# A change to a kernel

A Trainium2 kernel in raw Bass. Each change is traced through the code before it is run; then its result is given, and at the end why.

## The inputs

From the reference program:

~~~python
kernel_name = 'mk_gnn_preln_d1_gnn_r32_a22cc9'
_drawn_inputs = setup_inputs
def setup_inputs(seed: int=0):
    np.random.seed(seed)
    _w = jnp.asarray
    def _rec_inputs():
        import jax
        import jax.numpy as jnp
        _gk = jax.random.key(seed)
        x = -0.000202 + 1 * jax.random.normal(jax.random.fold_in(_gk, 1), (50000, 128), jnp.float32)
        src = jax.random.randint(jax.random.fold_in(_gk, 2), (25000,), 0, 50000, jnp.int32)
        dst = jnp.minimum((50000 * jax.random.uniform(jax.random.fold_in(_gk, 3), (25000,)) ** 2.0).astype(jnp.int32), 49999)
        _o = jnp.argsort(dst, stable=True)
        src = src[_o]
        dst = dst[_o]
        edge_weight = jax.random.uniform(jax.random.fold_in(_gk, 12), (25000,), jnp.float32, 0.0, 0.999998)
        return (x, src, dst, edge_weight)
    x, src, dst, edge_weight = _rec_inputs()
    def _L0_gnn_setup():
        import jax, jax.numpy as jnp
        import numpy as np
        N, E, H = (50000, 25000, 128)
        LN_EPS = 1e-05
        def layer_norm(x, gamma, beta):
            mu = jnp.mean(x, axis=-1, keepdims=True)
            var = jnp.mean((x - mu) ** 2, axis=-1, keepdims=True)
            return (x - mu) * jax.lax.rsqrt(var + LN_EPS) * gamma + beta
        key = jax.random.key(seed)
        ks = jax.random.split(key, 8)
        sc = 1.0 / np.sqrt(2 * H)
        return {'x': jax.random.normal(ks[0], (N, H), dtype=jnp.float32), 'edge_index': jax.random.randint(ks[1], (2, E), 0, N, dtype=jnp.int64), 'edge_weights': jax.random.uniform(ks[2], (E,), dtype=jnp.float32), 'msg_w': jax.random.normal(ks[3], (2 * H, H), dtype=jnp.float32) * sc, 'msg_b': jnp.zeros((H,), jnp.float32), 'msg_g': jnp.ones((H,), jnp.float32), 'msg_beta': jnp.zeros((H,), jnp.float32), 'upd_w': jax.random.normal(ks[4], (2 * H, H), dtype=jnp.float32) * sc, 'upd_b': jnp.zeros((H,), jnp.float32), 'upd_g': jnp.ones((H,), jnp.float32), 'upd_beta': jnp.zeros((H,), jnp.float32), 'gate_w': jax.random.normal(ks[5], (H, 1), dtype=jnp.float32) / np.sqrt(H), 'gate_b': jnp.zeros((1,), jnp.float32)}
    _L0_gnn_all = _L0_gnn_setup()
    _L0_gnn_in = {k: v for k, v in _L0_gnn_all.items() if k in ('msg_w', 'msg_b', 'msg_g', 'msg_beta', 'upd_w', 'upd_b', 'upd_g', 'upd_beta', 'gate_w', 'gate_b')}
    del _L0_gnn_all
    return {'x': x, 'src': src, 'dst': dst, 'edge_weight': edge_weight, 'L0_gnn_msg_w': _L0_gnn_in['msg_w'], 'L0_gnn_msg_b': _L0_gnn_in['msg_b'], 'L0_gnn_msg_g': _L0_gnn_in['msg_g'], 'L0_gnn_msg_beta': _L0_gnn_in['msg_beta'], 'L0_gnn_upd_w': _L0_gnn_in['upd_w'], 'L0_gnn_upd_b': _L0_gnn_in['upd_b'], 'L0_gnn_upd_g': _L0_gnn_in['upd_g'], 'L0_gnn_upd_beta': _L0_gnn_in['upd_beta'], 'L0_gnn_gate_w': _L0_gnn_in['gate_w'], 'L0_gnn_gate_b': _L0_gnn_in['gate_b']}
def setup_inputs(seed=0):
    import zlib
    import numpy as np
    out = dict(_drawn_inputs(seed))
    spreads = {'L0_gnn_msg_b': (0.0, 0.659),
     'L0_gnn_msg_g': (1.0, 0.6),
     'L0_gnn_msg_beta': (0.0, 0.8),
     'L0_gnn_upd_b': (0.0, 0.1),
     'L0_gnn_upd_g': (1.0, 0.2),
     'L0_gnn_upd_beta': (0.0, 0.276)}
    factors = {}
    for name, (base, spread) in spreads.items():
        noise = np.random.default_rng([zlib.crc32(name.encode()), seed]).standard_normal(out[name].shape)
        drawn = base * np.exp(spread * noise) if base else spread * noise
        out[name] = jnp.asarray(drawn.astype(out[name].dtype))
    for name, factor in factors.items():
        out[name] = (out[name] * factor).astype(out[name].dtype)
    return out
~~~

## The kernel

This version passes the check below. Parts that the changes do not touch are left out, as marked.

~~~python
from contextlib import ExitStack
import concourse.bass as bass
from concourse import mybir
N, E, H = 50000, 25000, 128
P = 128
G = 4
NG = -(-N // (P * G))
LAST_BASE = N - P * G
J = 196
EG = J // G
EPAD = P * J
FULL = E // J
REST = E - FULL * J
# ... lines 14 to 30 stand in the diff
class Group:
    def __init__(self, at, turn=None, un=0, bases=None):
        self.at, self.turn, self.un, self.bases = at, turn, un, bases
    def back(self, k):
        return Group(self.at - k, self.turn, self.un, self.bases)
    def times(self, c, d=0):
        return c * self.at + d if self.turn is None else self.turn * (c * self.un) + (c * self.at + d)
    def rounds(self, c, d=0, ring=4):
        a = c * (self.at // ring) + d
        return a if self.turn is None else self.turn * (c * self.un // ring) + a
class Steps:
# ... lines 42 to 45 left out
    def mark(self, ins):
        self.n += 1
        assert self.n <= self.per
# ... lines 49 to 51 left out
    def after(self, eng, g, n=None):
        eng.wait_ge(self.sem, g.times(self.per, self.per if n is None else n))
def run_steps(eng, step, n_groups, skew, lead, un, first=0, beside=None, until=None):
    turns = ((n_groups - 1 if until is None else until) - lead) // un
    stop = lead + turns * un
    for s in range(first, lead):
        step(Group(s))
    with eng.Fori(0, turns) as i:
        bases = {}
        for u in range(un):
            step(Group(lead + u, i, un, bases))
    for s in range(stop, n_groups + skew):
        step(Group(s))
        if beside is not None and s >= n_groups:
            beside(Group(s - n_groups))
def straight_steps(step, n_groups, skew, first, beside=None):
    for s in range(first, n_groups + skew):
# ... lines 69 to 74 stand in the diff
    return g.turn is not None or g.at >= n
def build(nc, x, src, dst, edge_weight, msg_w, msg_b, msg_g, msg_beta, upd_w, upd_b, upd_g, upd_beta,
          gate_w, gate_b, out):
    ctx = ExitStack()
    nc.disable_value_cache = True
    with ctx:
        def sb(name, shape, dt=f32):
            return ctx.enter_context(nc.sbuf_tensor(name, shape, dt))
        def sem(name):
            return ctx.enter_context(nc.semaphore(name))
# ... lines 85 to 97 left out
        acc = sb("acc", [P, 4, G, H])
        at_ = sb("at", [P, 2, G * H])
        xload = sb("xload", [P, XS, G, H])
# ... lines 101 to 104 left out
        be_msg = sb("be_msg", [P, H])
# ... lines 106 to 120 left out
        mv = sb("mv", [P, 4, 16, 2])
# ... lines 122 to 135 left out
        src_i = sb("src_i", [P, J], i32)
        cont_wb = sb("cont_wb", [P, 2 * J])
        dst_i = cont_wb[:, 0:J].bitcast(i32)
        w_f = cont_wb[:, J:2 * J]
        gidx = sb("gidx", [P, J], i32)
        sidx = sb("sidx", [P, J], i32)
# ... lines 142 to 145 left out
        prep = acc[:, :, :, :].rearrange("p a b c -> p (a b c)")
        def pre(i, n=J):
            return prep[:, i * (J + 4):i * (J + 4) + n]
        ones_j, run_f, run_b, is_last, cnt, viol, dst_f, is_first, ok = (pre(i) for i in range(9))
        cont = pre(9, J + 1)
# ... lines 151 to 157 left out
        h_dst = xload
        TAIL_SLOT = EG - RING
# ... lines 160 to 164 left out
        spare = ring[:, EPAD:EPAD + 5 * J + 8].bitcast(i32)
        rank_i = spare[:, 0:J]
        rec = spare[:, J:5 * J]
        stage_r, stage_e = spare[:, 5 * J:5 * J + 1], spare[:, 5 * J + 4:5 * J + 8]
        pt = ctx.enter_context(nc.psum_tensor("pt", [P, 2, G * H], f32))
        pm = ctx.enter_context(nc.psum_tensor("pm", [P, G, H], f32))
        pa = ctx.enter_context(nc.psum_tensor("pa", [P, G * H], f32))
        py = ctx.enter_context(nc.psum_tensor("py", [P, 2, G, 2 * H], f32))
# ... lines 173 to 188 left out
        s_x = [sem(f"x_loaded{i}") for i in range(XS)]
# ... lines 190 to 218 left out
        ed = stages("edge", {**common, "stats": 4, "h": 2, "ht": 1, "flip": 2,
                             "gamma_m": 1,
                             "gate": 2,
                             "rest": 1,
                             "msgw": 1,
                             "sum": G,
# ... lines 225 to 230 left out
        def slot(g, part, n=G):
            a = (g.at % RING) * 2 * G * H + part * G * H
            return rows4(ring[:, a:a + n * H])
        def one_mark(L, eng, g, ins):
            L.begin(eng, g)
            L.mark(ins)
        def row_stats(L, g, rows, at):
            for m in range(rows.shape[1]):
                last = nc.vector.bn_stats(st[:, g.at % 4, at + m, :], rows[:, m, :])
            return last
        def aggregate(L, g, n):
            for m in range(n):
                last = nc.vector.bn_aggr(mv[:, (g.at + 1) % 4, m, :], st[:, g.at % 4, m, :])
# ... lines 244 to 263 left out
        def minus_mean(dve, d, g, n, factor=-1.0):
            d["rstd"].after(dve, g.back(-1))
            s4 = (g.at + 1) % 4
            one_mark(d["nb"], dve, g, nc.vector.scalar_tensor_tensor(
                nb[:, s4, 0:n], mv[:, s4, 0:n, 0], factor, rs[:, s4, 0:n], ALU.mult, ALU.mult))
        def h_rows(g, dest, rows, at):
            s4 = (g.at + 1) % 4
            for m in range(rows.shape[1]):
                last = nc.scalar.activation(dest[:, m, :], rows[:, m, :], ACT.Relu, bias=nb[:, s4, at + m:at + m + 1],
                                            scale=rs[:, s4, at + m:at + m + 1])
            return last
        def squares(prod, slot, at, n=G, j=0, scale=float(H) ** -0.5):
            for k in range(n):
                last = nc.scalar.activation(junk[:, j, k, :], prod[:, k, 0:H], ACT.Square, scale=scale,
                                            accum_out=mv[:, slot, at + k, 1:2])
            return last
        def post(act, d, g, slot, at, n=G, scale=float(H) ** -0.5):
            d["upd"].after(act, g)
            squares(py[:, g.at % 2], slot, at, n, 0, scale)
            one_mark(d["post"], act, g, nc.scalar.activation(ge[:, g.at % 2, 0:n], py[:, g.at % 2, 0:n, H], ACT.Exp,
                                                             scale=-1.0))
        def gates(act, g, which):
            L, b = ed["gate"], g.at % 4
            if which == 0:
                ed["post"].after(act, g)
                L.begin(act, g)
                L.mark(nc.scalar.activation(e1[:, b, :], ge[:, g.at % 2, :], ACT.Ln, bias=1.0))
            else:
                L.wait()
                L.mark(nc.scalar.activation(gt[:, b, :], e1[:, b, :], ACT.Exp, scale=-1.0))
        def gated_relu(act, d, g, n=G, first=0, done=True):
            if first == 0:
                d["beta"].after(act, g)
            for k in range(first, n):
                last = nc.scalar.activation(t_buf[:, g.at % 4, k, :], t_buf[:, g.at % 4, k, :], ACT.Relu,
                                            scale=gt[:, g.at % 4, k:k + 1])
            if done:
                one_mark(d["relu"], act, g, last)
        def gain(dve, d, g, which, n=G):
# ... lines 303 to 313 left out
        def mix_row(g, k, h, xr, dest):
            return nc.vector.scalar_tensor_tensor(dest[:, k, :], h[:, k, :], omg[:, g.at % 4, k:k + 1], xr[:, k, :],
                                                  ALU.mult, ALU.add)
        def over_rows(v, n=G):
            return v[:, :].unsqueeze(1).to_broadcast([P, n, H])
        def by_std(t, prod, slot, at, row, op=ALU.mult, n=G, before_last=None):
            for k in range(n):
                if k == n - 1 and before_last is not None:
                    before_last()
                last = nc.vector.scalar_tensor_tensor(t[:, k, :], prod[:, k, 0:H], rs[:, slot, at + k:at + k + 1],
                                                      row[:, :], ALU.mult, op)
            return last
# ... lines 326 to 334 left out
        def _(sp):
            sp.wait_ge(s_memset, 1)
            def edge_column(dest, a, landed):
                for lo, hi in ((0, WIDE), (WIDE, FULL)):
                    sp.dma_start(dest[lo:hi, :], a[lo * J:hi * J].rearrange("(p j) -> p j", j=J)).then_inc(landed, 16)
# ... lines 340 to 348 left out
            def node_step(s):
                if live(s, NG):
                    if beyond(s, XS):
                        nd["mix"].after(sp, s.back(XS))
                    sp.dma_start(xload[:, s.at % XS], rows(x, s)).then_inc(s_x[s.at % XS], 16)
# ... lines 354 to 360 left out
                if s.turn is not None and s.at in (lead + 1, lead + 5):
                    i = (s.at - lead) // 4
                    sp.wait_ge(s_bounced[i], s.turn * (G * 16) + G * 16)
                    sp.dma_start(staged_dram[bass.ds(s.turn * (2 * P) + i * P, P), :], bounce[i]).then_inc(s_staged[i], 16)
# ... lines 365 to 374 left out
            def edge_step(g):
                ed["sum"].after(sp, g)
                c = g.times(G)
                v = sums_v[:, c:c + G, :] if g.turn is None else sums_v[:, bass.ds(c, G), :]
                sp.dma_start(v, acc[:, g.at % 4]).then_inc(s_sums[g.at % 4], 16)
                i = g.at - 3 - (DIRECT - RING)
                if g.turn is None and 0 <= i < STAGED:
                    q = i + DIRECT
                    ed["mix"].after(sp, Group(q - RING))
# ... lines 384 to 387 left out
                    sp.dma_start(slot(Group(q), 1), staged_dram[i * P:(i + 1) * P, :].rearrange("p (k h) -> p k h", k=G)
                                 ).then_inc(s_reload[i % 4], 16)
            run_steps(sp, edge_step, EG, 0, DIRECT - RING + 3 + STAGED, 4)
            for i in range(4):
                sp.wait_ge(s_st[i], 16 * len(range(i, NG, 4)))
                sp.wait_ge(s_sums[i], 16 * len(range(i, EG, 4)))
                sp.wait_ge(s_scat[i], 16 * G * len(range(i, EG, 4)))
            sp.wait_ge(s_to, 16)
        @block.gpsimd
        def _(pool):
# ... lines 398 to 400 left out
            nc.gpsimd.iota(tidx[:, 2:3], [[0, 1]], base=0, channel_multiplier=J).then_inc(s_const, 1)
            pool.wait_ge(s_const, 1)
            nc.gpsimd.affine_select(out=ident[:, :], in_=ones[:, :], compare_op=ALU.is_equal, fill=0.0, base=0,
# ... lines 404 to 408 left out
            pool.wait_ge(s_prep, FLAG)
            unordered = pool.value_load(flag_i[0:1, 0:1], min_val=0, max_val=1)
            with pool.If(unordered > 0):
# ... lines 412 to 414 left out
                with pool.Fori(0, J) as t:
# ... lines 416 to 424 left out
                pool.dma_start(rec[:, :], sorted_dram.rearrange("(p j) c -> p (j c)", j=J)).then_inc(s_back, 16)
# ... lines 426 to 428 left out
            if_tail = dict(bounds_check=pool.to_reg(N - 1), oob_is_err=False)
            def gather(dest, rows, idx, s):
                pool.indirect_dma_start(out=dest, out_offset=None, in_=rows,
                                        in_offset=bass.IndirectOffsetOnAxis(ap=idx, axis=0),
                                        **(if_tail if rows is x else {})).then_inc(s, 16)
# ... lines 434 to 436 left out
            def gather_src(g, k):
# ... lines 438 to 440 left out
                gather(slot(Group(g), 0)[:, k, :], x, src_i[:, c:c + 1], s_gsrc[g % 4])
            def gather_dst(g, k):
# ... lines 443 to 445 left out
                gather(slot(Group(g), 1)[:, k, :], x, gidx[:, c:c + 1], s_gdst[g % 4])
            pool.wait_ge(s_prep, BORDERS2)
# ... lines 448 to 451 left out
            pool.wait_ge(s_prep, TARGETS)
# ... lines 453 to 455 left out
            for g in range(NG):
                if 30 <= g < 30 + 4 * STAGED:
# ... lines 458 to 461 left out
                    gather(bounce[i % 2][:, k * H:(k + 1) * H], x, gidx[:, c:c + 1], s_bounced[i % 2])
# ... lines 463 to 467 left out
                nd["mix"].after(pool, Group(g))
            assert done == len(prefetch) and bounced == STAGED * G
            for g in range(AHEAD):
                ed["h"].after(pool, Group(g), 1)
                for k in range(G):
                    gather_src(g + RING, k)
            refills = [(part, g, k) for g in range(RING, EG)
                       for part in (((gather_src,) if g >= RING + AHEAD else ()) + ((gather_dst,) if g < DIRECT else ()))
# ... lines 476 to 478 left out
            pool.wait_ge(s_prep, INDICES)
            refilled = 0
            for g in range(EG):
                if g == EG - 2:
                    for i in range(4):
# ... lines 484 to 490 stand in the diff
                upto = min(len(refills), (g + 1) * len(refills) // REFILLED + 1)
                for part, q, k in refills[refilled:upto]:
                    if k == 0 and part is gather_src:
                        ed["h"].after(pool, Group(q - RING), 1)
                    elif k == 0:
                        ed["mix"].after(pool, Group(q - RING))
                    assert q - RING <= g + (AHEAD if part is gather_src else 0)
# ... lines 498 to 505 left out
        def _(dve):
            prep_n = [0]
            def link(ins):
                prep_n[0] += 1
                ins.then_inc(s_prep, 1)
                dve.wait_ge(s_prep, prep_n[0])
# ... lines 512 to 514 left out
            nc.vector.memset(cont[:, :], 0.0)
            nc.vector.memset(mv[:, :, :, :], 1.0)
            link(nc.vector.memset(ones_j, 1.0))
            dve.wait_ge(s_dst, 3 * 16)
            dve.wait_ge(s_const, 2)
            def node_rows(s):
                g = s.back(4)
                fin, new = live(g, NG), live(s, NG)
                if fin:
                    gain(dve, nd, g, 0)
                if new:
                    dve.wait_ge(s_x[s.at % XS], s.rounds(16, 16, XS))
                    L = nd["stats"]
                    row_stats(L, s, xload[:, s.at % XS, 0:1], 0)
                if fin:
                    gain(dve, nd, g, 1)
                if new:
                    row_stats(L, s, xload[:, s.at % XS, 1:2], 1)
                if fin:
                    gain(dve, nd, g, 2)
                if live(s.back(1), NG):
                    minus_mean(dve, nd, s.back(1), G)
                if new:
                    L.begin(dve, s)
                    L.mark(row_stats(L, s, xload[:, s.at % XS, 2:4], 2))
                if fin:
                    if beyond(g, 4):
                        dve.wait_ge(s_st[g.at % 4], g.rounds(16))
                    nd["rstd"].after(dve, s)
                    one_mark(nd["gamma"], dve, g, by_std(t_buf[:, g.at % 4], py[:, g.at % 2], s.at % 4, G, g_upd, ALU.mult, G,
                                                         L.wait if new else None))
                elif new:
# ... lines 547 to 549 left out
                if fin:
                    nd["gain"].after(dve, g)
                    for k in range(G):
                        last = mix_row(g, k, hrow[:, g.at % 4], xload[:, g.at % XS], o[:, g.at % 4])
                    one_mark(nd["mix"], dve, g, last)
# ... lines 555 to 562 left out
            def border_columns():
                link(nc.vector.tensor_copy(dst_f, dst_i[:, :]))
                nc.vector.tensor_scalar(dbf, ones[:, :], dst_f[:, 0:1], None, ALU.mult)
                link(nc.vector.tensor_scalar(dbl, ones[:, :], dst_f[:, J - 1:J], None, ALU.mult))
            border_columns()
            assert prep_n[0] == BORDERS1, prep_n
            nc.vector.tensor_tensor(viol[:, 0:J - 1], dst_f[:, 0:J - 1], dst_f[:, 1:J], ALU.is_gt)
            link(nc.vector.memset(viol[:, J - 1:J], 0.0))
            link(nc.vector.reduce_sum(col[:, 0:1], viol, AX.X))
            dve.wait_ge(s_prep_pe, 1)
            link(nc.vector.scalar_tensor_tensor(scr, pm[:, 0, :], dst_f[:, J - 1:J], below[:, :],
                                                ALU.is_lt, ALU.mult, accum_out=col[:, 1:2]))
            link(nc.vector.tensor_tensor(col[:, 2:3], col[:, 0:1], col[:, 1:2], ALU.add))
            assert prep_n[0] == VIOLATIONS, prep_n
            dve.wait_ge(s_prep_pe, 2)
            link(nc.vector.tensor_scalar(flag_i[0:1, 0:1], pm[0:1, 2, 0:1], 1.0, None, ALU.min))
            assert prep_n[0] == FLAG, prep_n
            unordered = dve.value_load(flag_i[0:1, 0:1], min_val=0, max_val=1)
            with dve.If(unordered > 0):
                fall = [0]
                def flink(ins, n=None):
                    fall[0] += 1
                    ins.then_inc(s_fall, 1)
                    dve.wait_ge(s_fall, fall[0] if n is None else n)
                nc.vector.memset(keys[:, E:EPAD], float(NO_NODE))
# ... lines 588 to 590 left out
                key_cols = keys[:, :].rearrange("p (q j) -> p q j", j=J)
                half = EPAD // 2
                with dve.Fori(0, J) as t:
                    d = dst_f[:, bass.ds(t, 1)]
                    for m in range(2):
                        nc.vector.tensor_scalar(smaller[:, m * half:(m + 1) * half], keys[:, m * half:(m + 1) * half], d, None,
                                                ALU.is_lt, ALU.add, accum_out=col[:, 4 + m:5 + m])
                    nc.vector.scalar_tensor_tensor(scr, key_cols[:, :, bass.ds(t, 1)].rearrange("p q a -> p (q a)"), d,
                                                   above[:, :], ALU.is_equal, ALU.mult,
# ... lines 600 to 603 left out
                    nc.vector.tensor_tensor(col[:, 7:8], col[:, 4:5], col[:, 5:6], ALU.add).then_inc(s_fall, 1)
                    dve.wait_ge(s_fall, t * 3 + 3)
                    nc.vector.tensor_tensor(rank_i[:, bass.ds(t, 1)], col[:, 7:8], col[:, 6:7],
                                            ALU.add).then_inc(s_fall, 1)
# ... lines 608 to 613 left out
                dve.wait_ge(s_back, 16)
                nc.vector.tensor_copy(src_i[:, :], rec_v[:, :, 0])
                nc.vector.tensor_copy(dst_i[:, :], rec_v[:, :, 1])
                nc.vector.tensor_copy(w_f[:, :], rec_v[:, :, 2].bitcast(f32)).then_inc(s_rank, 1)
                dve.wait_ge(s_rank, 2)
# ... lines 619 to 624 stand in the diff
            nc.vector.scalar_tensor_tensor(size_col[:, :], size_col[:, :], -1.0, size_col[:, :], ALU.mult, ALU.max)
            link(nc.vector.reduce_sum(wmean[:, :], w_all[:, :, :], AX.X))
            nc.vector.tensor_scalar(size_col[:, :], size_col[:, :], TINY, None, ALU.max)
            nc.vector.tensor_scalar(sign[:, :], sign[:, :], -1.0, None, ALU.add)
            nc.vector.tensor_scalar(bias_sum[0:1, :], bias_sum[0:1, :], 1.0 / H, None, ALU.mult)
            link(nc.vector.tensor_scalar(wmean[:, :], wmean[:, :], 1.0 / H, None, ALU.mult))
            nc.vector.scalar_tensor_tensor(bias[0:1, 0, 0:H], bias[0:1, 0, 0:H], bias_sum[0:1, 0:1], sign[0:1, :],
                                           ALU.subtract, ALU.mult)
            link(nc.vector.tensor_scalar(bias[0:1, 0, H:2 * H], bias[0:1, 0, H:2 * H], bias_sum[0:1, 1:2], None,
                                         ALU.subtract))
            nc.vector.tensor_scalar(w_u1[:, 0:H], w_all[:, 2, :], wmean[:, 2:3], None, ALU.subtract)
            link(nc.vector.tensor_copy(bias_b[0:1, 0, :], bias[0:1, 0, :]))
            link(nc.vector.tensor_tensor(bias[0:1, 1, :], bias[0:1, 0, :], bias_b[0:1, 0, :], ALU.subtract))
            link(nc.vector.tensor_copy(bias_b[0:1, 1, :], bias[0:1, 1, :]))
            link(nc.vector.tensor_tensor(bias[0:1, 2, :], bias[0:1, 1, :], bias_b[0:1, 1, :], ALU.subtract))
# ... lines 640 to 653 stand in the diff
            node_step(Group(2))
            nc.vector.tensor_copy(col[:, 9:10], run_f[:, J - 1:J])
            link(nc.vector.reduce_sum(col[:, 10:11], is_first, AX.X))
            dve.wait_ge(s_prep_pe, 3)
            nc.vector.scalar_tensor_tensor(carry_m[:, :], pm[:, 0, :], dst_f[:, J - 1:J], below[:, :],
                                           ALU.is_equal, ALU.mult)
            link(nc.vector.scalar_tensor_tensor(m2, pm[:, 1, :], dst_f[:, 0:1], above[:, :],
                                                ALU.is_equal, ALU.mult))
            assert prep_n[0] == MATRICES, prep_n
            link(nc.vector.tensor_tensor(cnt, run_f, run_b, ALU.add))
            node_step(Group(3))
            dve.wait_ge(s_prep_pe, 4)
            link(nc.vector.tensor_copy(col[:, 12:14], pm[:, 2, 0:2]))
# ... lines 667 to 669 left out
                                               ALU.subtract, ALU.mult)
            link(nc.vector.tensor_scalar(w_all[:, 3, :], w_all[:, 3, :], wmean[:, 3:4], size_col[:, :],
                                         ALU.subtract, ALU.mult))
            link(nc.vector.tensor_scalar(sizes, sizes, TINY, None, ALU.max))
            link(nc.vector.reciprocal(sizes, sizes))
# ... lines 675 to 701 stand in the diff
                    ed["rstd"].after(dve, s)
                    one_mark(ed["gamma"], dve, g, by_std(t_buf[:, g.at % 4], py[:, g.at % 2], s.at % 4, 3 * G, g_upd))
                    beta(dve, ed, g, t_buf[:, g.at % 4], be_upd)
                if new:
                    L.begin(dve, s)
# ... lines 707 to 710 left out
                    L.mark(row_stats(L, s, slot(s, 1), G))
                if live(q, EG):
                    weights = cont_wb[:, q.at * 2 * G + G:(q.at + 1) * 2 * G]
                    ed["gamma_m"].after(dve, q)
                    one_mark(ed["msgw"], dve, q, nc.vector.scalar_tensor_tensor(
                        acc[:, q.at % 4], acc[:, q.at % 4], 0.0, weights.unsqueeze(2).to_broadcast([P, G, H]),
                        ALU.max, ALU.mult))
                if node is not None:
                    node_sum(node)
                if fin:
                    ed["rest"].after(dve, g)
                    if beyond(g, 4):
                        dve.wait_ge(s_scat[g.at % 4], g.rounds(16 * G))
# ... lines 724 to 747 stand in the diff
                if s.turn is None and s.at == 0:
                    link(nc.vector.scalar_tensor_tensor(cnt, is_first, col[:, 12:13], cnt, ALU.mult, ALU.add))
                    nc.vector.tensor_scalar(col[:, 14:15], col[:, 12:13], 0.0, None, ALU.is_gt)
                    nc.vector.tensor_scalar(col[:, 15:16], col[:, 13:14], 0.0, None, ALU.is_gt)
                    link(nc.vector.scalar_tensor_tensor(cnt, is_last, col[:, 13:14], cnt, ALU.mult, ALU.add))
                    nc.vector.tensor_scalar(col[:, 16:17], col[:, 10:11], float(J), None, ALU.is_equal)
                    link(nc.vector.tensor_scalar(cnt, cnt, -1.0, None, ALU.add))
                elif s.turn is None and s.at == 1:
                    link(nc.vector.reciprocal(cnt, cnt))
                    nc.vector.tensor_scalar(ok[:, 0:J - 1], cont[:, 1:J], -1.0, 1.0, ALU.mult, ALU.add)
                    nc.vector.tensor_scalar(ok[:, J - 1:J], col[:, 15:16], -1.0, 1.0, ALU.mult, ALU.add)
                    nc.vector.tensor_tensor(col[:, 17:18], col[:, 16:17], col[:, 15:16], ALU.mult)
                    nc.vector.tensor_scalar(is_first, is_first, col[:, 14:15], None, ALU.mult)
                    link(nc.vector.tensor_tensor(cnt, cnt, w_f[:, :], ALU.mult))
                elif s.turn is None and s.at == 2:
                    cw_v = cont_wb[:, :].rearrange("p (g a k) -> p g a k", a=2, k=G)
                    nc.vector.tensor_copy(cw_v[:, :, 0, :], cont[:, 0:J].rearrange("p (g k) -> p g k", k=G))
# ... lines 765 to 777 stand in the diff
                    nc.vector.tensor_copy(tidx[:, 0:1], dst_f[:, 0:1])
                    link(nc.vector.scalar_tensor_tensor(tidx[:, 2:3], col[:, 10:11], -1.0, tidx[:, 2:3], ALU.add, ALU.add))
                    assert prep_n[0] == INDICES, prep_n
            run_steps(dve, node_step, NG, 0, 9, 8, first=4)
            for s in range(6):
                edge_step(Group(s), Group(NG + s))
            z = Group(0)
            tx, th = tail_x.unsqueeze(1), tail_h.unsqueeze(1)
            def tail_step(s):
                L = tl["stats"]
# ... lines 788 to 791 left out
                elif s.at == 2:
                    L.wait()
                    L.mark(nc.vector.bn_aggr(tail_mv[:, 0, :], tail_st[:, :]))
                elif s.at == 4:
                    tl["rstd"].after(dve, z)
                    one_mark(tl["nb"], dve, z, nc.vector.scalar_tensor_tensor(
                        tail_nb[:, :], tail_mv[:, 0, 0:1], -1.0, tail_rs[:, 0:1], ALU.mult, ALU.mult))
            straight_steps(edge_step, EG, 8, 6, tail_step)
            tl["msg"].after(dve, z)
            dve.wait_ge(s_tf, 16)
            one_mark(tl["sum"], dve, z, nc.vector.tensor_tensor(tail_a, pm[:, 0, :], tail_f, ALU.add))
# ... lines 803 to 805 left out
            one_mark(tl["mix"], dve, z, mix_row(z, 0, th, tx, tail_o.unsqueeze(1)))
            ed["final"].after(dve, Group(EG - 1))
            dve.wait_ge(tl["rstd"].sem, 2)
            one_mark(tl["gamma"], dve, z, nc.vector.scalar_tensor_tensor(
# ... lines 810 to 813 left out
        def _(act):
# ... lines 815 to 820 left out
            for dest, a in ((g_msg, msg_g), (be_msg, msg_beta), (g_upd, upd_g), (be_upd, upd_beta)):
# ... lines 822 to 824 left out
            act.wait_ge(s_prep, BORDERS1)
            def evacuate(d, g, dest, source, func, stage, flip):
                d[flip].after(act, g)
                one_mark(d[stage], act, g, nc.scalar.activation(dest, source, func))
            def node_step(s):
                r = s.back(6)
                if live(r, NG):
                    gated_relu(act, nd, r, 1, done=False)
                if live(s.back(1), NG):
                    nd["stats"].after(act, s.back(1))
                if live(s.back(4), NG):
                    nd["post"].after(act, s.back(4))
# ... lines 837 to 841 left out
                if live(g, NG):
                    evacuate(nd, g, ht_dst[:, g.at % 4, :], pt[:, g.at % 2, :], ACT.Copy, "ht", "flip")
                if not filling:
                    rstds(act, nd, s, 2 * G)
                if live(r, NG):
                    gated_relu(act, nd, r, first=1)
                node_h(s)
                node_post(s)
            def node_h(s):
                g = s.back(1)
                if live(g, NG):
                    nd["nb"].after(act, g)
                    one_mark(nd["h"], act, g, h_rows(g, hrow[:, g.at % 4], xload[:, g.at % XS], 0))
            def node_post(s):
# ... lines 856 to 867 stand in the diff
                    if live(node.back(1), NG):
                        nd["stats"].after(act, node.back(1))
# ... lines 870 to 876 stand in the diff
                        for b in range(2):
                            act.wait_ge(s_staged[b], 16 * STAGED // 2)
                    nc.scalar.activation(ht_src[:, g.at % 2, :], pt[:, 0, :], ACT.Copy)
                    ed["flip"].after(act, g)
                    one_mark(ed["ht"], act, g, nc.scalar.activation(ht_dst[:, (g.at + NG) % 4, :], pt[:, 1, :], ACT.Copy))
                if node is not None:
                    n = node.back(2)
                    if live(n, NG):
# ... lines 885 to 896 stand in the diff
                    H_.begin(act, g)
# ... lines 898 to 917 stand in the diff
            z = Group(0)
            def tail_std(n):
                nc.scalar.activation(tail_ln[:, n:n + 1], tail_mv[:, n, 1:2], ACT.Ln, bias=eps_col[:, :]
                                     ).then_inc(tl["ln"].sem, 1)
                act.wait_ge(tl["ln"].sem, n + 1)
                nc.scalar.activation(tail_rs[:, n:n + 1], tail_ln[:, n:n + 1], ACT.Exp, scale=-0.5
                                     ).then_inc(tl["rstd"].sem, 1)
            def tail_step(s):
                if s.at == 3:
                    tl["stats"].after(act, z)
                    tail_std(0)
                elif s.at == 5:
                    tl["nb"].after(act, z)
                    one_mark(tl["h"], act, z, nc.scalar.activation(tail_h, tail_x, ACT.Relu, bias=tail_nb[:, :],
                                                                   scale=tail_rs[:, 0:1]))
            straight_steps(edge_step, EG, 7, 6, tail_step)
            evacuate(tl, z, ht_dst[:, 0, 0:H], pt[:, 0, 0:H], ACT.Copy, "ht", "flip")
            evacuate(tl, z, at_[:, 1, 0:H], pa[:, 0:H], ACT.Copy, "at", "aflip")
            tl["upd"].after(act, z)
            nc.scalar.activation(junk[:, 0, 0, :], py[:, 0, 0, 0:H], ACT.Square, scale=float(H) ** -0.5,
                                 accum_out=tail_mv[:, 1, 1:2])
            one_mark(tl["post"], act, z, nc.scalar.activation(ge[:, 0, 0:1], py[:, 0, 0:1, H], ACT.Exp, scale=-1.0))
            tl["post"].after(act, z)
            tail_std(1)
            gated_relu(act, tl, z, 1)
        @block.tensor
        def _(pe):
            def flip(dest, rows):
                for k in range(rows.shape[1]):
                    last = nc.tensor.transpose(dest[:, k * H:(k + 1) * H], rows[:, k, :], ident[:, :])
                return last
# ... lines 949 to 955 left out
            pe.wait_ge(s_prep, BORDERS1)
            spread(pm[:, 0, :], dbf).then_inc(s_prep_pe, 1)
            pe.wait_ge(s_prep, VIOLATIONS)
            nc.tensor.matmul(pm[0:1, 2, 0:1], col[:, 2:3], ones[:, 0:1], start=True, stop=True).then_inc(s_prep_pe, 1)
            pe.wait_ge(s_prep, BORDERS2)
            spread(pm[:, 0, :], dbf)
            spread(pm[:, 1, :], dbl).then_inc(s_prep_pe, 1)
            def node_step(s):
                g = s.back(1)
                if live(g, NG):
                    nd["h"].after(pe, g)
                    one_mark(nd["flip"], pe, g, flip(pt[:, g.at % 2, :], hrow[:, g.at % 4]))
                g = s.back(2)
                if live(g, NG):
# ... lines 970 to 972 left out
                    for k in range(0, G, 2):
                        put_bias(py[:, g.at % 2, k:k + 2, 0:H + 1], H, 2 * H + 1)
                    for k in range(G):
                        last = nc.tensor.matmul(py[:, g.at % 2, k, 0:H + 1], ht_dst[:, g.at % 4, k * H:(k + 1) * H],
# ... lines 977 to 987 stand in the diff
                        ed["gamma_m"].after(pe, g.back(1))
                    if g.turn is None and g.at == 0:
                        pe.wait_ge(s_prep, MESSAGE_W)
                    put_bias(pm[:, :, :], 0, H)
                    for k in range(G):
                        nc.tensor.matmul(pm[:, k, :], ht_src[:, g.at % 2, k * H:(k + 1) * H], w_all[:, 0, :],
                                         start=False, stop=False)
# ... lines 995 to 1005 stand in the diff
                    else:
                        nd["gamma"].after(pe, Group(NG - 1))
                    ed["at"].after(pe, g)
                    for k in range(0, G, 2):
                        put_bias(py[:, g.at % 2, k:k + 2, 0:H + 1], H, 2 * H + 1)
                    for k in range(G):
                        nc.tensor.matmul(py[:, g.at % 2, k, 0:H], at_[:, g.at % 2, k * H:(k + 1) * H], w_all[:, 3, :],
                                         start=False, stop=False)
# ... lines 1014 to 1020 stand in the diff
                    ed["flip"].n = 1
                    ed["flip"].mark(flip(pt[:, 1, :], h_dst[:, (g.at + NG) % XS]))
            node_step(Group(0))
            node_step(Group(1))
            pe.wait_ge(s_prep, MATRICES)
            nc.tensor.matmul(pm[:, 2, 0:1], carry_m[:, :], col[:, 9:10], start=True, stop=True)
            nc.tensor.matmul(pm[:, 2, 1:2], m2, col[:, 10:11], start=True, stop=True).then_inc(s_prep_pe, 1)
            pe.wait_ge(s_b3, 16)
            pe.wait_ge(s_prep, WEIGHTS)
            run_steps(pe, node_step, NG, 2, 9, 8, first=2, beside=edge_step)
            straight_steps(edge_step, EG, 5, 2)
            z = Group(0)
            nc.tensor.matmul(pm[:, 0, :], carry_m[:, :], acc[:, (EG - 1) % 4, G - 1, :], start=True, stop=True
                             ).then_inc(tl["msg"].sem, 1)
            tl["h"].after(pe, z)
            nc.tensor.transpose(pt[:, 0, 0:H], tail_h, ident[:, :]).then_inc(tl["flip"].sem, 1)
# ... lines 1037 to 1046 left out
def kernel(**inputs):
# ... lines 1048 to 1056 left out
    out = nc.dram_tensor("out", (N, H), f32, kind="ExternalOutput").ap()
# ... lines 1058 to 1060 left out
~~~

## The check

Each version is built for the chip and then run in the instruction-level simulator with its race detector on. The run must end, and the outputs must be finite and agree with the reference within bounds. A version can fail by a data race, a semaphore race, a deadlock, NaN or inf, wrong values, a read of memory that it has not written, or a refusal by the build. The simulator fills memory that was never written with NaN and refuses most reads of bytes that still belong to an earlier tile.

## Change 1, to the kernel above

~~~diff
--- before.py
+++ after.py
@@ -14,17 +14,18 @@
 WIDE = 112
 RING = 32
 EARLY = 5
-AHEAD = 7
+AHEAD = 6
 REFILLED = 36
 STAGED = 14
 DIRECT = EG - STAGED
+HELD = EG - 3
 EPS = 1e-5
 FAR = float(1 << 20)
 TINY = 1e-30
 NO_NODE = 1 << 17
 EUN = 8
 XS = 8
-BORDERS1, VIOLATIONS, FLAG, WEIGHTS, BORDERS2, TARGETS, MATRICES, MESSAGE_W, INDICES = 3, 7, 8, 15, 17, 18, 21, 27, 37
+BORDERS1, VIOLATIONS, FLAG, BORDERS2, TARGETS, WEIGHTS, MATRICES, MESSAGE_W, INDICES = 3, 7, 8, 10, 11, 18, 21, 27, 38
 f32, bf16, i32 = mybir.dt.float32, mybir.dt.bfloat16, mybir.dt.int32
 u32, u8 = mybir.dt.uint32, mybir.dt.uint8
 ALU, ACT, AX = mybir.AluOpType, mybir.ActivationFunctionType, mybir.AxisListType
@@ -69,6 +70,11 @@
         step(Group(s))
         if beside is not None and s >= n_groups:
             beside(Group(s - n_groups))
+def edge_back(s, k):
+    g = s.at - k
+    if s.at < EG or g < HELD:
+        return s.back(k)
+    return Group(g - 1 if s.at > EG and g > HELD else -1)
 def live(g, n_groups):
     return g.turn is not None or 0 <= g.at < n_groups
 def beyond(g, n):
@@ -484,7 +490,7 @@
                         pool.wait_ge(s_sums[i], 16 * len(range(i, EG, 4)))
                     gather(tail_f, sums_dram, tidx[:, 2:3], s_tf)
                 pool.wait_ge(ed["final"].sem, g + 1)
-                ed["flip"].after(pool, Group(min(g + 6, EG - 1)))
+                ed["flip"].after(pool, Group(min(g + 5, EG - 1)))
                 for k in range(G):
                     c = g * G + k
                     scatter(o[:, g % 4, k, :], sidx[:, c:c + 1], s_scat[g % 4])
@@ -619,6 +625,12 @@
             with dve.Else():
                 nc.vector.memset(col[:, 8:9], 0.0)
             node_step(Group(0))
+            border_columns()
+            assert prep_n[0] == BORDERS2, prep_n
+            nc.vector.tensor_scalar(gidx[:, :], dst_f, float(N - 1), None, ALU.min)
+            link(nc.vector.tensor_tensor(cont[:, 1:J], dst_f[:, 1:J], dst_f[:, 0:J - 1], ALU.is_equal))
+            assert prep_n[0] == TARGETS, prep_n
+            nc.vector.tensor_tensor_scan(run_f, cont[:, 0:J], ones_j, 0.0, ALU.mult, ALU.add)
             dve.wait_ge(s_w, 11 * 16)
             nc.vector.tensor_scalar(sign[:, :], g_msg[:, :], 0.0, 2.0, ALU.is_ge, ALU.mult)
             nc.vector.reduce_sum(bias_sum[0:1, 0:2], bias[0:1, 0, 0:2 * H].rearrange("p (a h) -> p a h", a=2), AX.X)
@@ -640,14 +652,8 @@
             nc.vector.tensor_copy(bias_b[0:1, 2, :], bias[0:1, 2, :]).then_inc(s_bsplit, 1)
             dve.wait_ge(s_bsplit, 1)
             assert prep_n[0] == WEIGHTS, prep_n
-            border_columns()
-            assert prep_n[0] == BORDERS2, prep_n
             dve.wait_ge(s_e, 6 * 16)
             node_step(Group(1))
-            nc.vector.tensor_scalar(gidx[:, :], dst_f, float(N - 1), None, ALU.min)
-            link(nc.vector.tensor_tensor(cont[:, 1:J], dst_f[:, 1:J], dst_f[:, 0:J - 1], ALU.is_equal))
-            assert prep_n[0] == TARGETS, prep_n
-            nc.vector.tensor_tensor_scan(run_f, cont[:, 0:J], ones_j, 0.0, ALU.mult, ALU.add)
             nc.vector.tensor_tensor_scan(run_b[:, ::-1], cont[:, 1:J + 1][:, ::-1], ones_j, 0.0, ALU.mult, ALU.add)
             nc.vector.tensor_scalar(is_first, dst_f, dst_f[:, 0:1], None, ALU.is_equal)
             link(nc.vector.tensor_scalar(is_last, dst_f, dst_f[:, J - 1:J], None, ALU.is_equal))
@@ -675,27 +681,28 @@
             link(nc.vector.tensor_tensor(be_msg[:, :], be_msg[:, :], sizes, ALU.mult))
             assert prep_n[0] == MESSAGE_W, prep_n
             def edge_step(s, node=None):
-                g, m = s.back(7), s.back(4)
+                g, m = edge_back(s, 6), edge_back(s, 3)
                 fin, new, summing = live(g, EG), live(s, EG), live(m, EG)
                 if fin:
                     ed["gate"].after(dve, g)
                     one_mark(ed["rest"], dve, g, nc.vector.tensor_scalar(omg[:, g.at % 4, :], gt[:, g.at % 4, :], -1.0, 1.0,
                                                                          ALU.mult, ALU.add))
-                f = s.back(8)
+                f = edge_back(s, 7)
                 if live(f, EG):
                     final(dve, nc.vector, ed, f, o[:, f.at % 4])
                 if new:
                     dve.wait_ge(s_gsrc[s.at % 4], s.rounds(G * 16, G * 16))
                     L = ed["stats"]
                     row_stats(L, s, slot(s, 0), 0)
-                if live(s.back(1), EG):
-                    minus_mean(dve, ed, s.back(1), 2 * G, -0.5)
-                q = s.back(3)
+                if live(edge_back(s, 1), EG):
+                    minus_mean(dve, ed, edge_back(s, 1), 2 * G, -0.5)
+                q = edge_back(s, 3)
                 if live(q, EG):
                     if beyond(q, 4):
                         dve.wait_ge(s_sums[q.at % 4], q.rounds(16))
-                    ed["rstd"].after(dve, s)
-                    one_mark(ed["gamma_m"], dve, q, by_std(acc[:, q.at % 4], pm, s.at % 4, 2 * G, be_msg, ALU.add))
+                    scaled = s.back(1) if q.at == HELD else s
+                    ed["rstd"].after(dve, scaled)
+                    one_mark(ed["gamma_m"], dve, q, by_std(acc[:, q.at % 4], pm, scaled.at % 4, 2 * G, be_msg, ALU.add))
                 if node is not None:
                     node_rows(node)
                 if fin:
@@ -724,24 +731,25 @@
                     else:
                         dve.wait_ge(s_st[g.at], 16 * len(range(g.at, NG, 4)))
                 if summing:
-                    ed["msgw"].after(dve, m)
                     before = acc[:, (m.at - 1) % 4, G - 1, :]
                     S = ed["sum"]
                     S.begin(dve, m)
                 for k in range(G):
+                    if fin:
+                        last = mix_row(g, k, h_dst[:, (g.at + NG) % XS], slot(g, 1), o[:, g.at % 4])
+                        if k == G - 1:
+                            one_mark(ed["mix"], dve, g, last)
                     if summing:
                         if k:
                             S.wait()
+                        else:
+                            ed["msgw"].after(dve, m)
                         S.mark(nc.vector.scalar_tensor_tensor(acc[:, m.at % 4, k, :], before, cont_wb[:, m.at * 2 * G + k:m.at * 2 * G + k + 1],
                                                               acc[:, m.at % 4, k, :], ALU.mult, ALU.add))
                         before = acc[:, m.at % 4, k, :]
-                    if fin:
-                        last = mix_row(g, k, h_dst[:, (g.at + NG) % XS], slot(g, 1), o[:, g.at % 4])
                     if new and k in (0, 2):
                         L.wait()
                         moment(L, s, 2 * G, k // 2)
-                if fin:
-                    one_mark(ed["mix"], dve, g, last)
                 if new:
                     L.wait()
                     moment(L, s, 2 * G, 2)
@@ -765,13 +773,12 @@
                     nc.vector.tensor_copy(cw_v[:, :, 1, :], cnt.rearrange("p (g k) -> p g k", k=G))
                     nc.vector.tensor_scalar(col[:, 18:19], col[:, 17:18], -1.0, 1.0, ALU.mult, ALU.add)
                     link(nc.vector.tensor_scalar(is_first, is_first, -1.0, 1.0, ALU.mult, ALU.add))
+                    link(nc.vector.memset(acc[:, 3, G - 1, :], 0.0))
                 elif s.turn is None and s.at == 3:
-                    nc.vector.memset(acc[:, 3, G - 1, :], 0.0)
                     nc.vector.tensor_tensor(col[:, 19:20], col[:, 18:19], col[:, 14:15], ALU.mult)
                     link(nc.vector.tensor_tensor(ok, ok, is_first, ALU.mult))
                     nc.vector.tensor_scalar(col[:, 20:21], col[:, 19:20], -FAR, FAR, ALU.mult, ALU.add)
                     link(nc.vector.scalar_tensor_tensor(ok, dst_f, float(N), ok, ALU.is_lt, ALU.mult))
-                elif s.turn is None and s.at == 4:
                     link(nc.vector.tensor_scalar(ok, ok, -FAR, FAR, ALU.mult, ALU.add))
                     nc.vector.tensor_tensor(sidx[:, :], dst_f, ok, ALU.add)
                     nc.vector.tensor_tensor(tidx[:, 1:2], dst_f[:, 0:1], col[:, 20:21], ALU.add)
@@ -856,12 +863,13 @@
                 if live(s.back(3), NG):
                     post(act, nd, s.back(3), (s.at + 1) % 4, G)
             def edge_step(s, node=None):
-                if live(s.back(1), EG):
-                    ed["stats"].after(act, s.back(1))
-                if live(s.back(7), EG):
-                    ed["post"].after(act, s.back(7))
-                if live(s.back(3), EG):
-                    ed["square_m"].after(act, s.back(3))
+                p = s.back(1)
+                if live(edge_back(p, 0), EG):
+                    ed["stats"].after(act, edge_back(p, 0))
+                if live(edge_back(p, 5), EG):
+                    ed["post"].after(act, edge_back(p, 5))
+                if live(edge_back(p, 2), EG):
+                    ed["square_m"].after(act, edge_back(p, 2))
                 logs(act, ed, s, 4 * G, 1.0 / H)
                 rstds(act, ed, s, 4 * G)
                 if node is not None and live(node.back(4), NG):
@@ -870,7 +878,7 @@
                     nd["post"].after(act, node.back(4))
                     logs(act, nd, node, 2 * G)
                     rstds(act, nd, node, 2 * G)
-                g = s.back(2)
+                g = edge_back(s, 2)
                 if live(g, EG):
                     ed["flip"].after(act, g, 1)
                     if g.turn is None and g.at == 0:
@@ -885,12 +893,12 @@
                         evacuate(nd, n, ht_dst[:, n.at % 4, :], pt[:, n.at % 2, :], ACT.Copy, "ht", "flip")
                     if live(node.back(6), NG):
                         gated_relu(act, nd, node.back(6))
-                g = s.back(5)
+                g = edge_back(s, 4)
                 if live(g, EG):
                     evacuate(ed, g, at_[:, g.at % 2, :], pa[:, :], ACT.Copy, "at", "aflip")
-                if live(s.back(6), EG):
-                    post(act, ed, s.back(6), (s.at + 1) % 4, 3 * G, G, 1.0)
-                g = s.back(1)
+                if live(edge_back(s, 5), EG):
+                    post(act, ed, edge_back(s, 5), (s.at + 1) % 4, 3 * G, G, 1.0)
+                g = edge_back(s, 1)
                 if live(g, EG):
                     ed["nb"].after(act, g)
                     H_ = ed["h"]
@@ -898,20 +906,20 @@
                     H_.mark(h_rows(g, hrow[:, (g.at + NG) % 4], slot(g, 0), 0))
                 if node is not None:
                     node_h(node)
-                if live(s.back(6), EG):
-                    gates(act, s.back(6), 0)
+                if live(edge_back(s, 5), EG):
+                    gates(act, edge_back(s, 5), 0)
                 if live(g, EG):
                     H_.mark(h_rows(g, h_dst[:, (g.at + NG) % XS], slot(g, 1), G))
                 if node is not None:
                     node_post(node)
-                if live(s.back(6), EG):
-                    gates(act, s.back(6), 1)
-                if live(s.back(7), EG):
-                    ed["gate"].after(act, s.back(7))
-                    gated_relu(act, ed, s.back(7))
-                if live(s.back(2), EG):
-                    ed["msg"].after(act, s.back(2))
-                    one_mark(ed["square_m"], act, s.back(2), squares(pm, (s.at + 1) % 4, 2 * G, G, 1, 1.0))
+                if live(edge_back(s, 5), EG):
+                    gates(act, edge_back(s, 5), 1)
+                if live(edge_back(s, 6), EG):
+                    ed["gate"].after(act, edge_back(s, 6))
+                    gated_relu(act, ed, edge_back(s, 6))
+                if live(edge_back(s, 2), EG):
+                    ed["msg"].after(act, edge_back(s, 2))
+                    one_mark(ed["square_m"], act, edge_back(s, 2), squares(pm, (s.at + 1) % 4, 2 * G, G, 1, 1.0))
             run_steps(act, node_step, NG, 0, 9, 8)
             for s in range(6):
                 edge_step(Group(s), Group(NG + s))
@@ -977,11 +985,11 @@
                                                 w_u1[:, :], start=False, stop=k % 2 == 1)
                     one_mark(nd["upd"], pe, g, last)
             def edge_step(s):
-                g = s.back(5)
+                g = edge_back(s, 4)
                 if live(g, EG):
                     ed["sum"].after(pe, g)
                     one_mark(ed["aflip"], pe, g, flip(pa[:, :], acc[:, g.at % 4]))
-                g = s.back(2)
+                g = edge_back(s, 2)
                 if live(g, EG):
                     ed["ht"].after(pe, g)
                     if beyond(g, 1):
@@ -995,11 +1003,11 @@
                         last = nc.tensor.matmul(pm[:, k, :], ht_dst[:, (g.at + NG) % 4, k * H:(k + 1) * H], w_all[:, 1, :],
                                                 start=False, stop=k == G - 1)
                     one_mark(ed["msg"], pe, g, last)
-                g = s.back(1)
+                g = edge_back(s, 1)
                 if live(g, EG):
                     ed["h"].after(pe, g, 1)
                     one_mark(ed["flip"], pe, g, flip(pt[:, 0, :], hrow[:, (g.at + NG) % 4]))
-                g = s.back(5)
+                g = edge_back(s, 4)
                 if live(g, EG):
                     if beyond(g, 2):
                         ed["gamma"].after(pe, g.back(2))
@@ -1014,7 +1022,7 @@
                         last = nc.tensor.matmul(py[:, g.at % 2, k, 0:H + 1], ht_dst[:, (g.at + NG) % 4, k * H:(k + 1) * H],
                                                 w_u1[:, :], start=False, stop=k % 2 == 1)
                     one_mark(ed["upd"], pe, g, last)
-                g = s.back(1)
+                g = edge_back(s, 1)
                 if live(g, EG):
                     ed["h"].after(pe, g)
                     ed["flip"].begin(pe, g)
~~~

### Trace

1. The hunks, in order.
- Constants: `AHEAD` 7→6, `HELD = 46`, reordered `s_prep` marks, `INDICES` 37→38.
- `edge_back`: new group selector.
- Pool: `flip` wait before scatter moves from g+6 to g+5.
- DVE preparation: `border_columns`, `gidx`, `cont`, `run_f` move before the weights.
- DVE edge step: distances 7,4,8 become 6,3,7; `scaled` picks the `rs` slot; `mix` and `sum` change order (`acc`, `o`, `omg`).
- DVE indices: the `acc[:,3,G-1]` memset moves to s=2; `sidx`/`tidx` work moves to s=3.
- ACT: post, gates, relu, `at` come one step earlier (`mv`, `gt`, `ge`, `at_`).
- PE: `aflip` and `upd` at distance 4 (`pa`, `py`).

2. `edge_back`, EG=49.
- s=48 gives k=1→47, k=2→46, k=3→45.
- s=49: g=48,47,46 all return -1; k=4→45.
- s=50: k=1→48, k=2→47, k=3→46, k=4→-1, k=5→45.
- s=51: k=2→48, k=3→47, k=4→46, k=5→-1. s=53: k=6→46.
- Group 48 reaches k=4 at 53, k=5 at 54, k=6 at 55, k=7 at 56.
- PE runs to 53, ACT to 55, DVE to 56. Every group visits every stage once, and none is cut off. All three users are straight-line here, so `s.at` is absolute.

3. Is the statistics slot right over the hold?
- Group 48: stats go to mv slot 49%4=1. `rstd` 49 makes rs slot 1. `minus_mean` runs at s=50, waits `g.back(-1)`=49 and reads slot 1. `h_rows` uses the same (g+1)%4.
- Group 46: `squares` at s=48 writes slot 49%4=1. ACT at s=49 has p=48, `edge_back(p,2)`=46, so `square_m` is waited before `rstd` 49. `gamma_m` comes at s=50, where `scaled` is 49, slot 1. Correct.
- Group 47: `squares` at 50 into slot 3, `gamma_m` at 51 reads slot 3.
- Post of 46 at s=52 writes slot 1 columns 12..15; gamma at 53 reads slot 1. Correct.

4. Could ACT overwrite rs slot 1 at step 53 while DVE still reads it for `gamma_m` 46? Stats waits end after s=49. ACT step 52 did `d["upd"].after(act, g)` for 46; `upd` follows `aflip` 46, which waits `sum` 46, which follows `gamma_m` 46. Ordered. `minus_mean` 48 is covered by the `nb` wait at ACT step 50.

5. Does the steady pipeline cycle?
- DVE step s needs gate(s-6), from ACT step s-1. That needs upd(s-6) from PE step s-2, then aflip(s-6), then sum(s-6) from DVE step s-3.
- PE step s needs sum(s-4), from DVE step s-1; gamma_m(s-3), from DVE step s; and gamma(s-6), from DVE step s, which waits `rstd` s, issued early in ACT step s.
- ACT step s waits post(s-6), its own work of step s-1. Every dependency points backward or to an earlier place in the step.
- Hold: PE 50 msg(47) waits gamma_m(46) at DVE 50, whose `rstd` wait is only for 49. No cycle.

6. PSUM and ring buffers.
- `py`: upd(g) waits gamma(g-2). Group 0 or 1 waits nd gamma 97, which DVE does at node step 101, edge step 3; PE wants it at step 4.
- `pa`: aflip(g) follows upd(g-1) on PE, which waited at(g-1).
- `pm`: msg(g) waits gamma_m(g-1), which waits the `rstd` after its square.
- `ht_dst` slot (g+98)%4: post(g-4) on ACT at step g+1 waited upd(g-4), before ht(g) at g+2; `at_` slot g%2: post(g-2) on ACT at step g+3 waited upd(g-2), before at(g) at g+4.
- `acc` slot: gamma_m(q) comes at step q+3. The gate wait for q-3 implies aflip(q-4); at s=52, q=48, gate 45 was waited at 51 and covers aflip 44. `s_sums` covers the DMA.

7. The node handover. Edge gates(0) at ACT step 5 writes `gt` slot 0. Node 96 used slot 0; its relu ran at edge step 4 on ACT, after nd `beta`, itself after DVE's gain part. Edge gamma(0) at step 6 writes `t_buf` slot 0 after all six node-beside steps. mix(0) waits `s_st[0]` for 25 stores.

8. Preparation counts. FLAG 8; `border_columns` adds 2 =10; `cont` link =11; seven weight links =18; `is_last`, `reduce_sum`, `m2` =21. From 27: s=0 three =30, s=1 two =32, s=2 two =34, s=3 four =38. All assertions hold.

9. Who writes what sum(0) reads at s=3? `before` is `acc[:,3,G-1]`, floats 1920..2047, overlapping `cont` at 1800..1996. The memset follows the last `cont` read (the `cw_v` copy) at the end of s=2 and is linked. `cont_wb` is linked too.

10. Prep storage. gamma_m(0) at s=3 writes floats 0..511, containing only `ones_j`, `run_f` and part of `run_b`, all dead. At s=3 the index work reads `dst_f` (1200), `is_first` (1400), `ok` (1600), overwritten by groups 2 and 3 at s=5 and 6. `sidx` is done earlier than before. Closed.

11. Moving targets above `dve.wait_ge(s_e, 6 * 16)`: `gidx`, `cont`, `run_f` read only `dst_f`, `cont`, `ones_j`, so DVE is safe. Does Pool take `TARGETS` as proof that `src_i` landed? Pool's lines around 448-455, and the storage of `dbf`/`dbl`, are left out. Nothing printed shows a dependence; this stays a residue. PE's first `spread` finished before `dbf` is rewritten, by `wait_ge(s_prep_pe, 1)`.

12. Pool refills with `AHEAD`=6: src groups 38..48 (11) plus dst 32..34 (3), 56 entries at G=4. g=0 issues 2, g=1 to 4, g=2 to 5 (q-32=1≤2), g=7 to 13 (src 38: 6≤13), g=35 reaches 56. The assertion holds. Src 48 is issued after final(35), DVE step 42, before use at 48.

13. Scatter pacing: flip(g+5) is at PE step g+6, final(g) at DVE step g+7; g=43 waits flip 48 at PE step 50. mix(g) at g+6 needs scatter g-4, released at DVE step g+3. SP staging: mix(g-3) and sum(g) are both in DVE step g+3. At g=47 Pool waits all `s_sums`; sum 48 is at step 52. No cycle.

14. Mix/sum reorder: row 0 follows the `rest` wait; `msgw` is waited before the first sum; `mix` is marked at row 3. The stages hold separate counters, so the interleaving keeps them intact.

15. The riskiest new access is `gamma_m` of group 46 over the hold, closed by `scaled = s.back(1)` with its rstd wait. No printed line yields a fault; the residue is step 11. A pass is the forecast.

Verdict before the run: it passes the check (chance of passing: 83 in 100).

### Result

The version passed the check.

## Why change 1 passed

A near version failed with a data race:

~~~text
RaceCondition: Single-core race (core 0)
READ(mv) without proper synchronization with prior op WRITE(mv) which is DVE instruction #3807, but this READ is only synchronized with DVE instructions through #3789.
Prior Instruction I-5342 : DVE TensorScalarPtr wait:S[edge_stats]>=195 out=[dt.float32@mv_set+33:[[128, 128], [2, 8]]] in=[dt.float32@s_dif_set:[[8, 128], [1, 8]], 32, dt.float32@s_var_set:[[8, 128], [1, 8]]] op0=AluOpType.mult reverse0=False op1=AluOpType.add reverse1=False apply_transpose=False is_tensor_scalar_addr=False is_scalar_tensor_tensor=True is_tensor_tensor_scan=False negate_second_output=False  update:S[edge_stats]++1
[cut]
~~~

From that version to this one:

~~~diff
--- before.py
+++ after.py
@@ -864,10 +864,11 @@
                     post(act, nd, s.back(3), (s.at + 1) % 4, G)
             def edge_step(s, node=None):
-                if live(edge_back(s, 1), EG):
-                    ed["stats"].after(act, edge_back(s, 1))
-                if live(edge_back(s, 6), EG):
-                    ed["post"].after(act, edge_back(s, 6))
-                if live(edge_back(s, 3), EG):
-                    ed["square_m"].after(act, edge_back(s, 3))
+                p = s.back(1)
+                if live(edge_back(p, 0), EG):
+                    ed["stats"].after(act, edge_back(p, 0))
+                if live(edge_back(p, 5), EG):
+                    ed["post"].after(act, edge_back(p, 5))
+                if live(edge_back(p, 2), EG):
+                    ed["square_m"].after(act, edge_back(p, 2))
                 logs(act, ed, s, 4 * G, 1.0 / H)
                 rstds(act, ed, s, 4 * G)
~~~

The tightest place is ACT edge step 49, the first held step. `edge_back` returns group -1 there for distance 1, because group 48 is not below `HELD` = 46 and `s.at > EG` is false. But `logs` and `rstds` run unconditionally in that step, on the slot that group 48's statistics fill, 49 % 4 = 1. The wait must therefore follow the unheld pace. `p = s.back(1)` is group 48, and `edge_back(p, 0)` tests 48 < `EG`, so `ed["stats"].after(act, edge_back(p, 0))` waits for 4·49 = 196.

The near version used `edge_back(s, 1)`: no wait at step 49, and group 48's wait only at step 50. Its message fits. A DVE write waiting for `edge_stats` >= 195 = 4·48 + 3 is group 48's last mark. Its output at `mv_set+33` with eight elements of stride 2 is slot 1, variances 0 to 7. The reader is likely ACT's `logs` of step 49; the message does not name it and the body is left out.

The same edit restores `square_m` for group 46 at step 49; the `post` waits come out the same in both forms. The deciding rule is the checker's, stated in the message: a read needs synchronization through the write it consumes. The rescaled read in DVE step 50 is kept right by `scaled`.

On a chip. No chip run of this version is shown, and a pass in the simulator leaves that open.

The trace in hindsight. The forecast was right. Step 3 came nearest to deciding it: it placed group 48's statistics in slot 1, used `rstd` 49, and traced `edge_back(p,2)`=46. It never quoted the `stats` wait of group 48 through `edge_back(p, 0)`, the line the near version broke; step 4 only noted that stats waits end after s=49. Step 15 named `gamma_m` of group 46 as the riskiest access, a real one but not the one that failed nearby.



Step 11 left open whether Pool takes `TARGETS` as proof that `src_i` landed; the pass settles that for the simulator only. Steps 3 and 4 rest on the left-out `logs` and `rstds`, and step 7 on the left-out `gain` and node `beta`.

To carry over. When a drain delays some pipeline stages through a group selector but an unconditional stage keeps its old pace, check at the first held step that each wait feeding that stage follows the stage's pace, not the delayed consumers'.
